# A change to a kernel

A Trainium2 kernel in Tile for eight cores. Each change is traced through the code before it is run; then its result is given, and at the end why.

## The inputs

From the reference program:

~~~python
kernel_name = 'mk_decoder_preln_d1_seqx_r4_75b89a'
~~~

The reference program's inputs, by name, type and shape, before any split over the cores:

~~~text
x: bfloat16 [4, 512, 512]
ctx_1024: bfloat16 [4, 512, 256]
L0_attn_Wq: bfloat16 [512, 2048]
L0_attn_Wk: bfloat16 [512, 128]
L0_attn_Wv: bfloat16 [512, 128]
L0_attn_Wo: bfloat16 [2048, 512]
L0_xattn_in_proj_w: bfloat16 [512, 256]
L0_xattn_conv_w: bfloat16 [512, 1, 4]
L0_xattn_conv_b: bfloat16 [512]
L0_xattn_x_proj_w: bfloat16 [48, 512]
L0_xattn_dt_proj_w: bfloat16 [512, 16]
L0_xattn_dt_proj_b: bfloat16 [512]
L0_xattn_A_log: bfloat16 [512, 16]
L0_xattn_D: bfloat16 [512]
L0_ffn_gate_w: bfloat16 [32, 512]
L0_ffn_gate_bias: bfloat16 [32]
L0_ffn_fc1_w: bfloat16 [256, 512]
L0_ffn_fc2_w: bfloat16 [512, 256]
L0_ffn_w1: bfloat16 [32, 256, 256]
L0_ffn_w2: bfloat16 [32, 256, 256]
L0_ffn_shared_up_w: bfloat16 [1024, 512]
L0_ffn_shared_down_w: bfloat16 [512, 1024]
~~~

## The kernel

This version passes the check below.

~~~python
from contextlib import ExitStack
import numpy as np
import ml_dtypes
import concourse.bass as bass
from concourse import mybir
from concourse.libnrt import get_dma_mask_from_physical, logical_to_physical_core_id
F32 = mybir.dt.float32
BF = mybir.dt.bfloat16
F16 = mybir.dt.float16
AF = mybir.ActivationFunctionType
ALU = mybir.AluOpType
PSUM = bass.MemoryType.PSUM
POOL = mybir.EngineType.Pool
PAIR = ("core_a", "core_b")
ALL = ("core_a", "core_b", "hbm")
SCALE = float(1.0 / np.sqrt(128.0))
def input_shard_spec():
    return {
        "x": (PAIR, None, None),
        "ctx_1024": (PAIR, None, None),
        "L0_ffn_w1": (ALL, None, None),
        "L0_ffn_w2": (ALL, None, None),
        "L0_ffn_shared_up_w": (ALL, None),
        "L0_ffn_shared_down_w": (None, ALL),
    }
def _route(arm, peer):
    src = arm.logical
    dst = src - src % 8 + peer
    ps = logical_to_physical_core_id(src)
    pd = logical_to_physical_core_id(dst)
    return pd % 8, arm.pa.rid, get_dma_mask_from_physical(ps, pd)
def _consts():
    eye = np.eye(128, dtype=np.float32)
    mk = np.zeros((2, 128, 2, 128), np.float32)
    mk[0, :, 0] = eye
    mk[1, :, 1] = eye
    ic = np.zeros((128, 160), np.float32)
    ic[:, 0:128] = eye
    for n in range(32):
        ic[16 + n, 128 + n] = 1
        ic[80 + n, 128 + n] = 1
    return mk, ic
def _sz(dt):
    return 4 if dt == F32 else 2
def kernel(tc, ins, outs):
    nc = tc.nc
    out = outs[0]
    x = ins["x"]
    ctx = ins["ctx_1024"]
    W = {k.split("_", 2)[2] if k.startswith("L0_") else k: v for k, v in ins.items()}
    bf = ml_dtypes.bfloat16
    mk_np, ic_np = _consts()
    hS = nc.sync.partition_id() % 2
    own = bass.ds(hS, 1)
    hV = nc.vector.partition_id() % 2
    ownV = bass.ds(hV, 1)
    with ExitStack() as st:
        P = st.enter_context(tc.tile_pool(name="P", bufs=1))
        PS = st.enter_context(tc.tile_pool(name="PS", bufs=1, space=PSUM))
        DR = st.enter_context(tc.tile_pool(name="DR", bufs=1, space=bass.MemoryType.DRAM))
        nm = [0]
        def T(shape, dt, name, off, bufs=1):
            return P.tile(shape, dt, name=name, tag=name, bufs=bufs, offset=off)
        class Region:
            def __init__(self, base, size):
                self.p, self.end = base, base + size
            def __call__(self, shape, dt, name, bufs=1):
                n = _sz(dt) * int(np.prod(shape[1:]))
                n = (n + 31) // 32 * 32
                off = self.p
                self.p += n * bufs
                assert self.p <= self.end, (name, self.p, self.end)
                if bufs > 1:
                    return lambda: T(shape, dt, name, off, bufs)
                return T(shape, dt, name, off)
        def ps(tag, bufs, shape=(128, 512), dt=F32):
            nm[0] += 1
            return PS.tile(list(shape), dt, name=f"{tag}{nm[0]}", tag=tag, bufs=bufs)
        K = 1024
        base = [0]
        def region(size):
            size = int(size)
            r = base[0]
            base[0] += size
            return r, size
        cst = region(106.75 * K)
        rW, rA, rE, rM, rD, rX = (region(k * K) for k in (16, 16, 27, 10, 24, 8))
        C = Region(*cst)
        every = C([128, 8, 5120], BF, "every")
        gpar = C([128, 2, 2, 128], F32, "gpar")
        xdr = C([112, 512], F32, "xdr")
        gath = nc.dram_tensor("gath", [2, 8, 128, 512], BF).ap()
        cc = st.enter_context(
            tc.collective(
                replica_groups=[list(range(8))],
                shared_outs=[every[:], gpar[:], xdr[:], gath],
                sems=6,
            )
        )
        s_w, s_x, s_g, s_o = cc.sems[0], cc.sems[1], cc.sems[2:4], cc.sems[4:6]
        def cnt(src, dst):
            return bin(get_dma_mask_from_physical(
                logical_to_physical_core_id(src), logical_to_physical_core_id(dst)
            )).count("1")
        def pair_send(dst, srcs, sem, lat):
            for arm in tc.SwitchCoreId([POOL], n=128):
                r = arm.logical % 8
                tp, rid, mask = _route(arm, r ^ 1)
                cc.remote_dma(
                    dst, srcs[r % 2], remote_sem=sem, pid=tp, routing_id=rid, dma_engine_mask=mask
                )
                cc.wait_inc(sem, cnt(arm.logical ^ 1, arm.logical), acquire=[dst], expected_ns=lat)
        A = Region(rD[0] + 4 * K, 28 * K)
        D = Region(*rD)
        xnT = D([128, 4, 512], F16, "xnT")
        E = Region(*rE)
        blk = "(j two p) {0} -> two p j {1}"
        inw = A([128, 2, 256], BF, "inw")
        ctx_sb = A([128, 4, 256], BF, "ctx_sb")
        idc = C([128, 160], BF, "idc")
        xs = C([128, 2, 2, 512], BF, "xs")
        cw = C([128, 2, 4], BF, "cw")
        cb = C([128, 2], BF, "cb")
        xpw = A([48, 2, 128], BF, "xpw")
        dtw = C([128, 2, 112], BF, "dtw")
        dtb = C([128, 2], BF, "dtb")
        dpar = C([128, 2], BF, "dpar")
        alog = C([128, 2, 16], BF, "alog")
        wk = A([128, 4, 128], BF, "wk")
        wv = A([128, 4, 128], BF, "wv")
        nc.vector.memset(dtw[:], 0.0)
        nc.sync.dma_start(out=inw[:], in_=W["in_proj_w"].rearrange("(j two p) d -> two p j d", two=2, p=128)[own])
        nc.scalar.dma_start(out=ctx_sb[:], in_=ctx[0].rearrange("(b p) m -> p b m", p=128))
        nc.scalar.dma_start(out=idc[:], in_=nc.inline_tensor(ic_np.astype(bf), name="c_id")[:, :])
        nc.sync.dma_start(out=cw[:], in_=W["conv_w"].rearrange("(j two p) o t -> two p j (o t)", two=2, p=128)[own])
        nc.sync.dma_start(out=cb[:], in_=W["conv_b"].rearrange("(j two p) -> two p j", two=2, p=128)[own])
        nc.sync.dma_start(out=xpw[:], in_=W["x_proj_w"].rearrange("r (j two p) -> two r j p", two=2, p=128)[own])
        xv = x[0].rearrange("(j two p) d -> p j two d", two=2, p=128)
        for j in range(2):
            nc.scalar.dma_start(out=xs[:, j], in_=xv[:, j])
        dv = W["dt_proj_w"].rearrange("(j two p) r -> two p j r", two=2, p=128)
        nc.sync.dma_start(out=dtw[:, :, 0:16], in_=dv[own])
        nc.sync.dma_start(out=dtb[:], in_=W["dt_proj_b"].rearrange("(j two p) -> two p j", two=2, p=128)[own])
        nc.sync.dma_start(out=alog[:], in_=W["A_log"].rearrange("(j two p) n -> two p j n", two=2, p=128)[own])
        nc.sync.dma_start(out=dpar[:], in_=W["D"].rearrange("(j two p) -> two p j", two=2, p=128)[own])
        nc.sync.dma_start(out=wk[:], in_=W["Wk"].rearrange("(k p) e -> p k e", p=128))
        nc.sync.dma_start(out=wv[:], in_=W["Wv"].rearrange("(k p) e -> p k e", p=128))
        w1n = E([128, 4, 2, 256], BF, "w1n")
        w2n = E([128, 4, 2, 256], BF, "w2n")
        upn = E([128, 4, 128], BF, "upn")
        dnn = E([128, 4, 128], BF, "dnn")
        xn = E([128, 4, 512], F16, "xn")
        gb = C([128, 32], BF, "gb")
        mk = C([128, 2, 128], F32, "mk")
        nc.sync.dma_start(out=w1n[:], in_=W["w1"].rearrange("e (a p) l -> p e a l", p=128))
        nc.sync.dma_start(out=w2n[:], in_=W["w2"].rearrange("e (a p) l -> p e a l", p=128))
        nc.sync.dma_start(out=upn[:], in_=W["shared_up_w"].rearrange("p (k d) -> p k d", k=4))
        nc.sync.dma_start(out=dnn[:], in_=W["shared_down_w"].rearrange("(k p) i -> p k i", p=128))
        WQ = W["Wq"].rearrange("(k p) e -> p k e", p=128)
        def wload(name, slot, src):
            t = T([128, 4, 512], BF, name, slot)
            nc.sync.dma_start(out=t[:], in_=src)
            return t
        WO = W["Wo"].rearrange("(k p) e -> p k e", p=128)
        wqs = [wload(f"wq{k}", rW[0] + 4 * K * k, WQ[:, :, 512 * k : 512 * (k + 1)]) for k in (0, 1)]
        nc.sync.dma_start(out=gb[:], in_=W["gate_bias"][:].unsqueeze(0).to_broadcast([128, 32]))
        nc.sync.dma_start(out=mk[:], in_=nc.inline_tensor(mk_np, name="c_mk")[own])
        idb = idc[:, 0:128]
        idh = C([128, 128], F16, "idh")
        nc.vector.tensor_copy(idh[:], idb)
        idf = C([128, 128], F32, "idf")
        nc.gpsimd.tensor_copy(idf[:], idb)
        cbf = C([128, 2], F32, "cbf")
        nc.vector.tensor_copy(cbf[:], cb[:])
        cwf = C([128, 2, 4], F32, "cwf")
        nc.vector.tensor_copy(cwf[:], cw[:])
        mhalf = C([128, 1], F32, "mhalf")
        nc.vector.memset(mhalf[:], -0.5)
        ctxT = A([128, 2, 512], BF, "ctxT")
        inT = A([128, 2, 256], BF, "inT")
        t = ps("m", 3, (128, 2, 512), BF)
        for m in range(2):
            for b in range(4):
                nc.tensor.transpose(
                    t[:, m, b * 128 : (b + 1) * 128], ctx_sb[:, b, m * 128 : (m + 1) * 128], idb
                )
        nc.scalar.copy(ctxT[:], t[:])
        t = ps("m", 3, (128, 2, 256), BF)
        for m in range(2):
            for b in range(2):
                nc.tensor.transpose(
                    t[:, m, b * 128 : (b + 1) * 128], inw[:, b, m * 128 : (m + 1) * 128], idb
                )
        nc.vector.tensor_copy(inT[:], t[:])
        u = C([128, 2, 512], F32, "u")
        xh = A([128, 2, 515], BF, "xh")
        xl = A([128, 2, 515], BF, "xl")
        nc.gpsimd.memset(xh[:, :, 0:3], 0.0)
        nc.gpsimd.memset(xl[:, :, 0:3], 0.0)
        uh = A([128, 2, 512], BF, "uh")
        ul = A([128, 2, 512], BF, "ul")
        xin = []
        for e in range(2):
            p = ps("m", 3)
            xin.append(p)
            for k in range(2):
                nc.tensor.matmul(
                    p[:], lhsT=inT[:, k, e * 128 : (e + 1) * 128], rhs=ctxT[:, k, :],
                    start=(k == 0), stop=(k == 1),
                )
        diag = A([128, 8, 128], BF, "diag")
        for e in range(2):
            for k in range(4):
                nc.vector.tensor_scalar(
                    diag[:, e * 4 + k, :], idb, cwf[:, e, k : k + 1], None, ALU.mult
                )
        for e in range(2):
            p = xin[e]
            nc.scalar.copy(xh[:, e, 3:515], p[:])
            nc.vector.tensor_tensor(xl[:, e, 3:515], p[:], xh[:, e, 3:515], ALU.subtract)
            q = ps("S", 2)
            i = 0
            for s in (xh, xl):
                for k in range(4):
                    nc.tensor.matmul(
                        q[:], lhsT=diag[:, e * 4 + k, :], rhs=s[:, e, k : k + 512],
                        start=(i == 0), stop=(i == 7),
                    )
                    i += 1
            nc.scalar.activation(u[:, e, :], q[:], AF.Silu, bias=cbf[:, e : e + 1])
            nc.vector.tensor_copy(uh[:, e, :], u[:, e, :])
            nc.vector.tensor_tensor(ul[:, e, :], u[:, e, :], uh[:, e, :], ALU.subtract)
        xpT = A([128, 2, 112], BF, "xpT")
        nc.gpsimd.memset(xpT[:], 0.0)
        t = ps("m", 3, (128, 2, 64), BF)
        for e in range(2):
            nc.tensor.transpose(t[:, e, 0:48], xpw[:, e, :], idb[0:48, 0:48])
        nc.vector.tensor_copy(xpT[:, :, 0:48], t[:, :, 0:48])
        nc.vector.tensor_copy(xpT[:, :, 64:112], t[:, :, 0:48])
        dtT = C([112, 2, 128], BF, "dtT")
        nc.vector.tensor_copy(dtw[:, :, 64:80], dtw[:, :, 0:16])
        t = ps("m", 3, (128, 2, 128), BF)
        for j in range(2):
            nc.tensor.transpose(t[0:112, j, :], dtw[:, j, :], idb)
        nc.vector.tensor_copy(dtT[:], t[0:112, :, :])
        p = ps("m", 3)
        for e in range(2):
            for k, s in enumerate((uh, ul)):
                nc.tensor.matmul(
                    p[0:112, :], lhsT=xpT[:, e, :], rhs=s[:, e, :],
                    start=(e == 0 and k == 0), stop=(e == 1 and k == 1),
                )
        xdp = T([112, 512], F32, "xdp", rW[0] + 8 * K)
        nc.scalar.copy(xdp[:], p[0:112, :])
        pair_send(xdr[:], (xdp[:], xdp[:]), s_x, 5000)
        mine = T([128, 5120], BF, "mine", rM[0])
        for e in range(4):
            t = ps("Sm"[e % 2], 2 + e % 2, (128, 1024), BF)
            for kl in range(2):
                for a in range(2):
                    nc.tensor.transpose(
                        t[:, kl * 256 + a * 128 : kl * 256 + (a + 1) * 128],
                        w1n[:, e, a, kl * 128 : (kl + 1) * 128], idb,
                    )
                    nc.tensor.transpose(
                        t[:, 512 + kl * 256 + a * 128 : 512 + kl * 256 + (a + 1) * 128],
                        w2n[:, e, a, kl * 128 : (kl + 1) * 128], idb,
                    )
            (nc.scalar.copy if e % 2 else nc.vector.tensor_copy)(mine[:, e * 1024 : (e + 1) * 1024], t[:])
        t = ps("m", 3, (128, 1024), BF)
        for k in range(4):
            nc.tensor.transpose(t[:, k * 128 : (k + 1) * 128], upn[:, k, :], idb)
            nc.tensor.transpose(t[:, 512 + k * 128 : 512 + (k + 1) * 128], dnn[:, k, :], idb)
        nc.vector.tensor_copy(mine[:, 4096:5120], t[:])
        fc1T = C([128, 4, 256], BF, "fc1T")
        fc2T = C([128, 2, 512], BF, "fc2T")
        gwT = C([128, 4, 32], BF, "gwT")
        with tc.manual_schedule(engines={mybir.EngineType.SP}):
            for k in (2, 3):
                wqs.append(wload(f"wq{k}", rW[0] + 4 * K * k, WQ[:, :, 512 * k : 512 * (k + 1)]))
            fc1n = T([128, 2, 512], BF, "fc1n", rA[0])
            fc2n = T([128, 4, 256], BF, "fc2n", rA[0] + 2 * K)
            gwn = T([32, 512], BF, "gwn", rA[0] + 4 * K)
            nc.sync.dma_start(out=fc1n[:], in_=W["fc1_w"].rearrange("(a p) d -> p a d", p=128))
            nc.sync.dma_start(out=fc2n[:], in_=W["fc2_w"].rearrange("(a p) d -> p a d", p=128))
            nc.sync.dma_start(out=gwn[:], in_=W["gate_w"][:, :])
            wos = [None, None] + [
                wload(f"wo{k}", rA[0] + k * 4 * K, WO[:, 4 * k : 4 * k + 4, :]) for k in (2, 3)
            ]
            for k in range(2):
                wos[k] = wload(f"wo{k}", rW[0] + 4 * K * k, WO[:, 4 * k : 4 * k + 4, :])
        f_s6 = C([128, 6], F32, "s6", 4)
        f_mv = C([128, 2], F32, "mv", 4)
        f_rs = C([128, 1], F32, "rs", 4)
        def ln_stats(src):
            s6, mv, rs = f_s6(), f_mv(), f_rs()
            nc.vector.bn_stats(s6[:], src)
            nc.vector.bn_aggr(mv[:], s6[:])
            nc.vector.tensor_scalar(mv[:, 1:2], mv[:, 1:2], 1e-5, None, ALU.add)
            nc.gpsimd.tensor_tensor(rs[:], mv[:, 1:2], mhalf[:], ALU.pow)
            return mv, rs
        for b in range(4):
            mv, rs = ln_stats(xs[:, b // 2, b % 2, :])
            nc.vector.tensor_scalar(
                xn[:, b, :], xs[:, b // 2, b % 2, :], mv[:, 0:1], rs[:], ALU.subtract, ALU.mult
            )
            t = ps("m", 3, (128, 4, 128), F16)
            for k in range(4):
                nc.tensor.transpose(t[:, k, :], xn[:, b, k * 128 : (k + 1) * 128], idh[:])
            nc.scalar.copy(xnT[:, :, b * 128 : (b + 1) * 128], t[:])
        xqT = C([128, 4, 2, 128], F16, "xqT")
        for j in range(2):
            nc.vector.tensor_copy(
                xqT[:, :, j : j + 1, :],
                xnT[:].rearrange("p k (j two q) -> p k j two q", j=2, two=2)[:, :, j, ownV, :],
            )
        kT = C([128, 512], F16, "kT")
        p = ps("m", 3)
        for k in range(4):
            nc.tensor.matmul(p[:], lhsT=wk[:, k, :], rhs=xnT[:, k, :], start=(k == 0), stop=(k == 3))
        nc.scalar.copy(kT[:], p[:])
        va = C([128, 4, 129], F16, "va")
        nc.gpsimd.memset(va[:, :, 128:129], 1.0)
        p = ps("m", 3)
        for b in range(4):
            for k in range(4):
                nc.tensor.matmul(
                    p[:, b * 128 : (b + 1) * 128], lhsT=xnT[:, k, b * 128 : (b + 1) * 128],
                    rhs=wv[:, k, :], start=(k == 0), stop=(k == 3),
                )
        nc.vector.tensor_copy(va[:, :, 0:128], p[:].rearrange("p (b e) -> p b e", b=4))
        aexp = C([128, 2, 16], F32, "aexp")
        nc.scalar.activation(aexp[:], alog[:], AF.Exp)
        aneg = C([128, 2, 16], F32, "aneg")
        nc.vector.tensor_scalar(aneg[:], aexp[:], -1.0, None, ALU.mult)
        dtbf = C([128, 2], F32, "dtbf")
        nc.vector.tensor_copy(dtbf[:], dtb[:])
        dpf = C([128, 2], F32, "dpf")
        nc.vector.tensor_copy(dpf[:], dpar[:])
        f_pT = D([128, 4, 512], F16, "pT", 2)
        f_qT = D([128, 2, 256], F16, "qT", 2)
        f_o16 = D([128, 2, 2, 128], F16, "o16", 2)
        f_rc = C([128, 2, 1], F32, "rc", 4)
        oTt = D([128, 16, 256], F16, "oT")
        H = [dict() for _ in range(8)]
        def at_q(hp, a):
            d = H[hp]
            wq = wqs[hp // 2]
            if a == 0:
                d["qp"] = ps("m", 3)
            p = d["qp"]
            for k in range(4):
                c = (hp % 2) * 256 + a * 128
                nc.tensor.matmul(
                    p[:, a * 256 : (a + 1) * 256], lhsT=wq[:, k, c : c + 128],
                    rhs=xqT[:, k, :, :], start=(k == 0), stop=(k == 3),
                )
            if a == 1:
                d["q"] = f_qT()
                nc.scalar.copy(d["q"][:], p[:].rearrange("p (a q) -> p a q", a=2))
        def at_s(hp, t4):
            d = H[hp]
            if t4 == 0:
                d["p"] = f_pT()
            s = ps("S", 2)
            nc.tensor.matmul(
                s[:], lhsT=kT[:, t4 * 128 : (t4 + 1) * 128], rhs=d["q"][:], start=True, stop=True
            )
            nc.scalar.activation(d["p"][:, t4, :], s[:], AF.Exp, scale=SCALE)
        def at_av(hp):
            d = H[hp]
            d["av"] = []
            for qb in range(2):
                av = ps("m", 3, (128, 2, 129))
                for a in range(2):
                    for t4 in range(4):
                        c = a * 256 + qb * 128
                        nc.tensor.matmul(
                            av[:, a, :], lhsT=d["p"][:, t4, c : c + 128], rhs=va[:, t4, :],
                            start=(t4 == 0), stop=(t4 == 3),
                        )
                d["av"].append(av)
        def at_norm(hp):
            d = H[hp]
            d["o"] = f_o16()
            for qb in range(2):
                rc = f_rc()
                av = d["av"][qb]
                nc.vector.reciprocal(rc[:], av[:, :, 128:129])
                nc.vector.tensor_tensor(
                    d["o"][:, qb, :, :], av[:, :, 0:128], rc[:].to_broadcast([128, 2, 128]), ALU.mult
                )
        def at_t(hp):
            d = H[hp]
            t = ps("m", 3, (128, 4, 128), F16)
            for a in range(2):
                for qb in range(2):
                    nc.tensor.transpose(t[:, a * 2 + qb, :], d["o"][:, qb, a, :], idh[:])
            nc.scalar.copy(
                oTt[:, 2 * hp : 2 * hp + 2, :].rearrange("p a q -> p (a q)"),
                t[:].rearrange("p a q -> p (a q)"),
            )
        E2 = Region(*rE)
        f_da = E2([128, 2, 256], F32, "da", 4)
        f_ss = E2([128, 2, 256], F32, "ss", 7)
        f_bs = E2([128, 1, 256], F32, "bs", 3)
        f_yt = lambda: T([128, 2, 256], F32, "yt", rE[0] + 8 * K + 14 * K + 3 * K)
        carry = C([128, 16, 2], F32, "carry")
        U = [dict() for _ in range(32)]
        y = [None, None]
        def lsl(i):
            c = i // 16
            return slice(c * 256, (c + 1) * 256)
        def sc_bc(i):
            u_ = [(0, i), (1, i - 2)]
            u_ = [(k, m) for k, m in u_ if 0 <= m < 32]
            bc = ps("bc", 2, (128, 2, 256))
            for k, m in u_:
                col = 128 + 16 * k + m % 16
                nc.tensor.matmul(
                    bc[:, k, :], lhsT=idc[0:112, col : col + 1].to_broadcast([112, 128]),
                    rhs=xd[:, lsl(m)], start=True, stop=True,
                )
            if i < 32:
                bs = f_bs()
                nc.scalar.copy(bs[:, 0, :], bc[:, 0, :])
                U[i]["bs"] = bs
            if i >= 2:
                U[i - 2]["c"] = bc
        def sc_da(i):
            da = f_da()
            U[i]["da"] = da
            for j in range(2):
                nc.scalar.activation(
                    da[:, j, :], dt[:, j, lsl(i)], AF.Exp, scale=aneg[:, j, i % 16 : i % 16 + 1]
                )
        def sc_db(i):
            ss = f_ss()
            U[i]["s"] = ss
            nc.gpsimd.tensor_tensor(
                ss[:], dtu[:, :, lsl(i)], U[i]["bs"][:].to_broadcast([128, 2, 256]), ALU.mult
            )
        def sc_scan(i):
            ss, da = U[i]["s"], U[i]["da"]
            for j in range(2):
                nc.vector.tensor_tensor_scan(
                    ss[:, j, :], da[:, j, :], ss[:, j, :],
                    0.0 if i < 16 else carry[:, i % 16, j : j + 1], ALU.mult, ALU.add,
                )
        def sc_carry(i):
            if i < 16:
                nc.gpsimd.tensor_copy(carry[:, i, :], U[i]["s"][:, :, 255])
        def sc_mul(i):
            ss = U[i]["s"]
            nc.vector.tensor_tensor(
                ss[:], ss[:], U[i]["c"][:, 1:2, :].to_broadcast([128, 2, 256]), ALU.mult
            )
        def sc_add(i):
            if i % 2:
                nc.gpsimd.tensor_tensor(U[i]["s"][:], U[i - 1]["s"][:], U[i]["s"][:], ALU.add)
        def sc_sum(i):
            if i % 2:
                n = i % 16
                if n == 1:
                    y[i // 16] = ps("y", 1, (128, 2, 256))
                nc.tensor.matmul(
                    y[i // 16][:], lhsT=idf[:], rhs=U[i]["s"][:], start=(n == 1), stop=(n == 15)
                )
        def step(i, extras):
            if i + 2 < 34:
                sc_bc(i + 2)
            if i + 2 < 32:
                sc_da(i + 2)
            if 0 <= i - 1 < 32:
                sc_carry(i - 1)
            if i + 1 < 32:
                sc_db(i + 1)
            if i < 32:
                sc_scan(i)
            if 0 <= i - 2 < 32:
                sc_add(i - 2)
            if 0 <= i - 1 < 32:
                sc_mul(i - 1)
            for f in extras:
                f()
            if 0 <= i - 3 < 32:
                sc_sum(i - 3)
        at_q(0, 0)
        at_q(0, 1)
        for t4 in range(4):
            at_s(0, t4)
        at_q(1, 0)
        at_q(1, 1)
        A2 = Region(*rA)
        x1 = A2([128, 2, 512], F32, "x1")
        z = A2([128, 2, 512], F32, "z")
        x2 = A2([128, 2, 512], F32, "x2")
        f_nb = C([128, 1], F32, "nb", 2)
        OP = [None, None]
        def oproj(qb, lo, hi):
            if lo == 0:
                OP[qb] = ps("m", 3)
            for k in range(lo, hi):
                nc.tensor.matmul(
                    OP[qb][:], lhsT=oTt[:, k, qb * 128 : (qb + 1) * 128], rhs=wos[k // 4][:, k % 4, :],
                    start=(k == 0), stop=(k == 15),
                )
        LS = [None, None]
        def x1_a(qb):
            nc.vector.tensor_tensor(
                x1[:, qb : qb + 1, :], OP[qb][:].unsqueeze(1), xs[:, qb, ownV, :], ALU.add
            )
            LS[qb] = ln_stats(x1[:, qb, :])
        def x1_b(qb):
            mv, rs = LS[qb]
            nb = f_nb()
            nc.vector.tensor_scalar(nb[:], mv[:, 0:1], rs[:], -1.0, ALU.mult, ALU.mult)
            nc.scalar.activation(z[:, qb, :], x1[:, qb, :], AF.Silu, bias=nb[:], scale=rs[:])
        f_g = A2([128, 2, 2, 128], F32, "g", 2)
        YT = [None, None]
        def fin_a(c):
            L = slice(c * 256, (c + 1) * 256)
            YT[c] = yt = f_yt()
            for j in range(2):
                nc.vector.scalar_tensor_tensor(
                    yt[:, j, :], u[:, j, L], dpf[:, j : j + 1], y[c][:, j, :], ALU.mult, ALU.add
                )
        def fin_b(c):
            L = slice(c * 256, (c + 1) * 256)
            G[c] = g = f_g()
            yt = YT[c]
            for j in range(2):
                nc.vector.tensor_tensor(
                    g[:, :, j, :], yt[:, j, :].rearrange("p (r l) -> p r l", r=2),
                    z[:, j, L].rearrange("p (r l) -> p r l", r=2), ALU.mult,
                )
            pair_send(gpar[:, c], (g[:, 1], g[:, 0]), s_g[c], 4000)
        D2 = Region(*rD)
        f_nf = D2([128, 512], F32, "nf", 1)
        f_nh = D2([128, 512], BF, "nh", 1)
        f_nl = D2([128, 512], BF, "nl", 1)
        f_nxT = D2([128, 4, 128], BF, "nxT", 2)
        f_nlT = D2([128, 4, 128], BF, "nlT", 2)
        f_hs = D2([128, 8, 128], BF, "hs", 2)
        f_rl = D2([128, 2, 2, 128], BF, "rl", 3)
        f_rw = D2([128, 2, 2, 128], BF, "rw", 2)
        f_hT = D2([128, 2, 2, 128], BF, "hT", 2)
        f_xl = D2([128, 2, 128], BF, "xlT", 2)
        f_yl = D2([128, 2, 128], BF, "ylT", 2)
        f_ob = D2([128, 512], BF, "ob", 2)
        f_cwT = D2([32, 128], BF, "cwT", 2)
        GS = {k: C([128, n], F32, "g_" + k) for k, n in
              (("ex", 32), ("sc", 32), ("sb", 32), ("m8", 32), ("gs", 8), ("g8", 8), ("pen", 4),
               ("t8", 8), ("ws", 32), ("sum", 1))}
        f_cwb = C([128, 32], BF, "cwb", 2)
        N = [dict(), dict()]
        def h_x2(j, g):
            p = ps("m", 3)
            for c in range(4):
                jj, hh = c // 2, c % 2
                pc = p[:, c * 128 : (c + 1) * 128]
                nc.tensor.matmul(pc, lhsT=g[:, hh, jj, :], rhs=mk[:, hh, :], start=True, stop=False)
                nc.tensor.matmul(pc, lhsT=gpar[:, j, jj, :], rhs=mk[:, 1 - hh, :], start=False, stop=True)
            nc.vector.tensor_tensor(x2[:, j, :], x1[:, j, :], p[:], ALU.add)
            N[j]["ln"] = ln_stats(x2[:, j, :])
        def h_nf(j):
            mv, rs = N[j]["ln"]
            nf, nh = f_nf, f_nh
            nc.vector.tensor_scalar(nf[:], x2[:, j, :], mv[:, 0:1], rs[:], ALU.subtract, ALU.mult)
            nc.scalar.copy(nh[:], nf[:])
        def h_nl(j):
            nc.vector.tensor_tensor(f_nl[:], f_nf[:], f_nh[:], ALU.subtract)
        def h_t(j, which):
            s = (f_nh, f_nl)[which]
            d = (f_nxT, f_nlT)[which]()
            N[j]["nx" if which == 0 else "nl"] = d
            t = ps("m", 3, (128, 4, 128), BF)
            for k in range(4):
                nc.tensor.transpose(t[:, k, :], s[:, k * 128 : (k + 1) * 128], idb)
            nc.scalar.copy(d[:], t[:])
        def h_gate(j):
            lg = ps("m", 3, (128, 32))
            i = 0
            for s in (N[j]["nx"], N[j]["nl"]):
                for k in range(4):
                    nc.tensor.matmul(
                        lg[:], lhsT=s[:, k, :], rhs=gwT[:, k, :], start=(i == 0), stop=(i == 7)
                    )
                    i += 1
            ex = N[j]["ex"] = GS["ex"]
            nc.scalar.activation(ex[:], lg[:], AF.Exp, scale=-1.0)
        def h_route(j):
            ex = N[j]["ex"]
            sc, sb, m8, gs, g8, pen, t8, wsl_, sm = (GS[k] for k in
                ("sc", "sb", "m8", "gs", "g8", "pen", "t8", "ws", "sum"))
            nc.vector.tensor_scalar(ex[:], ex[:], 1.0, None, ALU.add)
            nc.vector.reciprocal(sc[:], ex[:])
            nc.vector.tensor_tensor(sb[:], sc[:], gb[:], ALU.add)
            for q in range(4):
                nc.vector.max(out=m8[:, 8 * q : 8 * q + 8], in_=sb[:, 8 * q : 8 * q + 8])
            nc.vector.memset(gs[:, 4:8], -1e30)
            m83 = m8[:].rearrange("p (a b) -> p a b", a=4)
            nc.vector.tensor_tensor(gs[:, 0:4], m83[:, :, 0], m83[:, :, 1], ALU.add)
            nc.vector.max(out=g8[:], in_=gs[:])
            nc.vector.tensor_scalar(pen[:], gs[:, 0:4], g8[:, 1:2], -1e30, ALU.is_lt, ALU.mult)
            sb3 = sb[:].rearrange("p (a b) -> p a b", a=4)
            nc.vector.tensor_tensor(
                sb3, sb3, pen[:].unsqueeze(2).to_broadcast([128, 4, 8]), ALU.add
            )
            nc.vector.max(out=t8[:], in_=sb[:])
            nc.vector.scalar_tensor_tensor(wsl_[:], sb[:], t8[:, 7:8], sc[:], ALU.is_ge, ALU.mult)
            nc.vector.tensor_reduce(sm[:], wsl_[:], mybir.AxisListType.X, ALU.add)
            nc.vector.reciprocal(sm[:], sm[:])
            cwb = N[j]["cwb"] = f_cwb()
            nc.vector.tensor_scalar(cwb[:], wsl_[:], sm[:], 2.5, ALU.mult, ALU.mult)
        def h_cw(j):
            cwb = N[j]["cwb"]
            t = ps("m", 3, (128, 128), BF)
            nc.tensor.transpose(t[0:32, :], cwb[:], idb)
            cwT = f_cwT()
            nc.vector.tensor_copy(cwT[:], t[0:32, :])
            cwd = DR.tile([32, 128], BF, name=f"cwd{j}", tag=f"cwd{j}")
            nc.sync.dma_start(out=cwd[:], in_=cwT[:])
            cwbc = T([128, 32, 1, 128], BF, f"cwbc{j}", rE[0] if j else rM[0])
            nc.sync.dma_start(
                out=cwbc[:].rearrange("p a b c -> p (a b c)"),
                in_=cwd[:].rearrange("e t -> (e t)").unsqueeze(0).to_broadcast([128, 4096]),
            )
            N[j]["cw"] = cwbc
        def l_lat(j):
            xlT = N[j]["xl"] = f_xl()
            nxT = N[j]["nx"]
            p = ps("m", 3, (128, 2, 128))
            for a in range(2):
                for k in range(4):
                    nc.tensor.matmul(
                        p[:, a, :], lhsT=fc1T[:, k, a * 128 : (a + 1) * 128], rhs=nxT[:, k, :],
                        start=(k == 0), stop=(k == 3),
                    )
            nc.scalar.copy(xlT[:], p[:])
        def l_up(j, i):
            nxT = N[j]["nx"]
            if i == 0:
                N[j]["hs"] = f_hs()
            p = ps("S", 2, (128, 4, 128))
            for a in range(4):
                for k in range(4):
                    nc.tensor.matmul(
                        p[:, a, :], lhsT=every[:, i + a, 4096 + k * 128 : 4096 + (k + 1) * 128],
                        rhs=nxT[:, k, :], start=(k == 0), stop=(k == 3),
                    )
            rl = f_rl()
            r3 = rl[:].rearrange("p a b t -> p (a b) t")
            nc.scalar.activation(r3, p[:], AF.Relu)
            nc.vector.tensor_tensor(N[j]["hs"][:, i : i + 4, :], r3, r3, ALU.mult)
        def l_down(j):
            acc = N[j]["acc"] = ps("m", 3)
            for i in range(8):
                nc.tensor.matmul(
                    acc[:], lhsT=N[j]["hs"][:, i, :], rhs=every[:, i, 4608:5120], start=(i == 0), stop=False
                )
        def e_up(j, ep):
            p = ps("S", 2, (128, 2, 2, 128))
            w = every[:, ep // 2]
            xlT = N[j]["xl"]
            for e2 in range(2):
                o = ((2 * ep + e2) % 4) * 1024
                for a in range(2):
                    for k in range(2):
                        nc.tensor.matmul(
                            p[:, e2, a, :], lhsT=w[:, o + k * 256 + a * 128 : o + k * 256 + (a + 1) * 128],
                            rhs=xlT[:, k, :], start=(k == 0), stop=(k == 1),
                        )
            rl, rw, hT = f_rl(), f_rw(), f_hT()
            nc.scalar.activation(rl[:], p[:], AF.Relu)
            nc.vector.tensor_tensor(
                rw[:], rl[:], N[j]["cw"][:, 2 * ep : 2 * ep + 2].to_broadcast([128, 2, 2, 128]), ALU.mult
            )
            nc.vector.tensor_tensor(hT[:], rw[:], rl[:], ALU.mult)
            N[j][ep] = hT
        def e_down(j, ep):
            w = every[:, ep // 2]
            hT = N[j][ep]
            if ep == 0:
                N[j]["yl"] = ps("m", 3, (128, 2, 128))
            yl = N[j]["yl"]
            for e2 in range(2):
                o = ((2 * ep + e2) % 4) * 1024 + 512
                for b in range(2):
                    for a in range(2):
                        nc.tensor.matmul(
                            yl[:, b, :], lhsT=w[:, o + a * 256 + b * 128 : o + a * 256 + (b + 1) * 128],
                            rhs=hT[:, e2, a, :], start=(ep == 0 and e2 == 0 and a == 0 and b == 0),
                            stop=(ep == 15 and e2 == 1 and a == 1), skip_group_check=True,
                        )
        ov = out.rearrange("b (j two p) d -> j b two p d", two=2, p=128)
        def tail(j):
            acc, yl = N[j]["acc"], N[j]["yl"]
            ylT, ob = f_yl(), f_ob()
            nc.scalar.copy(ylT[:], yl[:])
            for b in range(2):
                nc.tensor.matmul(
                    acc[:], lhsT=ylT[:, b, :], rhs=fc2T[:, b, :], start=False, stop=(b == 1)
                )
            nc.vector.tensor_tensor(ob[:], acc[:], x2[:, j, :], ALU.add)
            for arm in tc.SwitchCoreId([POOL, mybir.EngineType.SP], n=128):
                r = arm.logical % 8
                if r == 0:
                    cc.wait_inc(s_o[j], sum(cnt(arm.logical + q, arm.logical) for q in range(1, 8)), acquire=[gath])
                    nc.sync.dma_start(out=ov[j, 0, 0], in_=ob[:])
                    for q in range(1, 8):
                        nc.sync.dma_start(out=ov[j, q // 2, q % 2], in_=gath[j, q])
                else:
                    tp, rid, mask = _route(arm, 0)
                    cc.remote_dma(
                        gath[j, r], ob[:], remote_sem=s_o[j], pid=tp, routing_id=rid, dma_engine_mask=mask
                    )
        def fc_t(which):
            if which == 0:
                t = ps("m", 3, (128, 4, 256), BF)
                for k in range(4):
                    for a in range(2):
                        nc.tensor.transpose(
                            t[:, k, a * 128 : (a + 1) * 128], fc1n[:, a, k * 128 : (k + 1) * 128], idb
                        )
                nc.vector.tensor_copy(fc1T[:], t[:])
            elif which == 1:
                t = ps("m", 3, (128, 2, 512), BF)
                for k in range(2):
                    for a in range(4):
                        nc.tensor.transpose(
                            t[:, k, a * 128 : (a + 1) * 128], fc2n[:, a, k * 128 : (k + 1) * 128], idb
                        )
                nc.vector.tensor_copy(fc2T[:], t[:])
            else:
                t = ps("m", 3, (128, 4, 32), BF)
                for k in range(4):
                    nc.tensor.transpose(t[:, k, :], gwn[:, k * 128 : (k + 1) * 128], idb[0:32, 0:32])
                nc.scalar.copy(gwT[:], t[:])
        inc = []
        def gather_weights():
            inc.append(cc.remote_dma_broadcast_einops(
                every[:], mine[:], remote_sem=s_w, repeat="R p f -> S p R f"
            ))
        G = [None, None]
        X = {i: [] for i in range(40)}
        def add(i, f, *a):
            X[i].append(lambda: f(*a))
        for i in range(14):
            hp = 1 + i // 2
            if i % 2 == 0:
                add(i, at_s, hp, 0)
                add(i, at_s, hp, 1)
                if hp >= 2:
                    add(i, at_t, hp - 2)
                if hp < 7:
                    if hp == 1:
                        add(i, at_q, hp + 1, 0)
                    add(i, at_q, hp + 1, 1)
            else:
                add(i, at_s, hp, 2)
                add(i, at_s, hp, 3)
                add(i, at_av, hp - 1)
                if hp < 6:
                    add(i, at_q, hp + 2, 0)
                add(i, at_norm, hp - 1)
        b = 14
        add(b, at_t, 6)
        add(b, at_av, 7)
        add(b, at_norm, 7)
        add(b + 1, oproj, 0, 0, 8)
        add(b + 1, at_t, 7)
        add(b + 2, oproj, 0, 8, 16)
        add(b + 2, x1_a, 0)
        add(b + 3, oproj, 1, 0, 8)
        add(b + 3, x1_b, 0)
        add(b + 4, oproj, 1, 8, 16)
        add(b + 4, x1_a, 1)
        add(b + 5, x1_b, 1)
        for k in range(3):
            add(1 + 2 * k, fc_t, k)
        add(2, gather_weights)
        F = max(19, b + 6)
        add(19, fin_a, 0)
        add(F, fin_b, 0)
        F += 3
        add(F, lambda: h_x2(0, G[0]))
        add(F + 1, h_nf, 0)
        add(F + 2, h_nl, 0)
        add(F + 2, h_t, 0, 0)
        add(F + 2, h_t, 0, 1)
        add(F + 3, h_gate, 0)
        add(F + 3, h_route, 0)
        add(F + 3, lambda: cc.wait_inc(s_w, inc[0], acquire=[every[:]]))
        add(F + 3, l_lat, 0)
        add(F + 4, h_cw, 0)
        add(F + 4, l_up, 0, 0)
        add(F + 5, l_up, 0, 4)
        add(F + 6, l_down, 0)
        ne = [0]
        def moe(j):
            ep = ne[0]
            if ep < 16:
                e_up(j, ep)
            if 1 <= ep <= 16:
                e_down(j, ep - 1)
            ne[0] += 1
        for i in range(F + 7, 34):
            add(i, moe, 0)
        with tc.manual_schedule(engines={
            mybir.EngineType.PE, mybir.EngineType.Activation, mybir.EngineType.DVE, POOL,
        }):
            xd32 = A([112, 512], F32, "xd32")
            nc.vector.tensor_tensor(xd32[:], xdp[:], xdr[:], ALU.add)
            xd = C([112, 512], BF, "xd")
            nc.vector.tensor_copy(xd[:], xd32[:])
            nc.vector.tensor_tensor(xd[64:112, :], xd32[64:112, :], xd[64:112, :], ALU.subtract)
            dt = T([128, 2, 512], F32, "dt", rX[0])
            dtu = T([128, 2, 512], F32, "dtu", rX[0] + 4 * K)
            sc_bc(0)
            for j in range(2):
                p = ps("m", 3)
                nc.tensor.matmul(p[:], lhsT=dtT[:, j, :], rhs=xd[:], start=True, stop=True)
                nc.scalar.activation(dt[:, j, :], p[:], AF.Softplus, bias=dtbf[:, j : j + 1])
                nc.vector.tensor_tensor(dtu[:, j, :], dt[:, j, :], u[:, j, :], ALU.mult)
            sc_da(0)
            sc_bc(1)
            sc_da(1)
            sc_db(0)
            for i in range(35):
                step(i, X[i])
            fin_a(1)
            fin_b(1)
            stages = [
                lambda: h_x2(1, G[1]), lambda: h_nf(1), lambda: (h_nl(1), h_t(1, 0)),
                lambda: (h_t(1, 1), l_lat(1)), lambda: (h_gate(1), h_route(1)), lambda: h_cw(1),
            ]
            for q in range(20):
                if ne[0] <= 16:
                    moe(0)
                    if ne[0] == 17:
                        tail(0)
                if q >= 4 and q - 4 < len(stages):
                    stages[q - 4]()
            l_up(1, 0)
            l_up(1, 4)
            l_down(1)
            ne[0] = 0
            for ep in range(17):
                moe(1)
            tail(1)
~~~

## The check

Each version is built for the chip and then run in the instruction-level simulator with its race detector on. The run must end, and the outputs must be finite and agree with the reference within bounds. A version can fail by a data race, a semaphore race, a deadlock, NaN or inf, wrong values, a read of memory that it has not written, or a refusal by the build. The simulator fills memory that was never written with NaN and refuses most reads of bytes that still belong to an earlier tile. Tile gives a tile its slot at its first write; tiles of one tag take their slots in the order in which the code first writes them, while other ready work may be reordered; a deadlock over slots is found when the kernel is built. The race detector takes semaphore waits and drains, with what follows from them, as order. Queue order serves between TensorE's matmuls and transposes, except in the row-tile case below; on another engine it does not order a compute instruction's write after an earlier compute instruction's read, whatever the distance. It also counts as data races, when nothing orders them, two engines on one PSUM bank and 32-partition quadrant, reads included; two matmuls from different row tiles of one tiling mode into one bank and quadrant; and two Pool instructions in which different Q7 cores both read or both write the same 16 partitions, the cores being counted from each operand's start partition. A wait on an engine's compute instruction covers its earlier compute instructions. Most reads of SBUF or PSUM bytes last written under another tensor's name are refused, padding included.

## Change 1, to the kernel above

~~~diff
--- before.py
+++ after.py
@@ -7,6 +7,7 @@
 F32 = mybir.dt.float32
 BF = mybir.dt.bfloat16
 F16 = mybir.dt.float16
+I32 = mybir.dt.int32
 AF = mybir.ActivationFunctionType
 ALU = mybir.AluOpType
 PSUM = bass.MemoryType.PSUM
@@ -340,7 +341,11 @@
         f_pT = D([128, 4, 512], F16, "pT", 2)
         f_qT = D([128, 2, 256], F16, "qT", 2)
         f_o16 = D([128, 2, 2, 128], F16, "o16", 2)
-        f_rc = C([128, 2, 1], F32, "rc", 4)
+        rcs = C([128, 32], F32, "rcs")
+        rbad = C([128, 32], BF, "rbad")
+        rbig = C([128, 32], BF, "rbig")
+        nbad = C([1, 1], I32, "nbad")
+        f_mx = C([128, 1], F32, "mx", 2)
         oTt = D([128, 16, 256], F16, "oT")
         H = [dict() for _ in range(8)]
         def at_q(hp, a):
@@ -384,11 +389,11 @@
             d = H[hp]
             d["o"] = f_o16()
             for qb in range(2):
-                rc = f_rc()
+                rc = rcs[:, 4 * hp + 2 * qb : 4 * hp + 2 * qb + 2].unsqueeze(2)
                 av = d["av"][qb]
-                nc.vector.reciprocal(rc[:], av[:, :, 128:129])
+                nc.vector.reciprocal(rc, av[:, :, 128:129])
                 nc.vector.tensor_tensor(
-                    d["o"][:, qb, :, :], av[:, :, 0:128], rc[:].to_broadcast([128, 2, 128]), ALU.mult
+                    d["o"][:, qb, :, :], av[:, :, 0:128], rc.to_broadcast([128, 2, 128]), ALU.mult
                 )
         def at_t(hp):
             d = H[hp]
@@ -510,6 +515,58 @@
             nc.vector.tensor_tensor(
                 x1[:, qb : qb + 1, :], OP[qb][:].unsqueeze(1), xs[:, qb, ownV, :], ALU.add
             )
+        def at_flag():
+            nc.vector.tensor_scalar(rbig[:], rcs[:], 1.0, None, ALU.is_gt)
+            nc.vector.scalar_tensor_tensor(rbad[:], rcs[:], 2.0**-25, rbig[:], ALU.is_lt, ALU.max)
+            p = ps("m", 3, (128, 32))
+            nc.tensor.matmul(p[0:1, :], lhsT=va[:, 0, 128:129], rhs=rbad[:], start=True, stop=True)
+            nc.vector.tensor_reduce(nbad[:], p[0:1, :], mybir.AxisListType.X, ALU.add)
+        def at_safe():
+            for hp in range(8):
+                d = H[hp]
+                wq = T([128, 4, 256], BF, f"wqr{hp}", rD[0] + 20 * K)
+                nc.scalar.dma_start(out=wq[:], in_=WQ[:, :, 256 * hp : 256 * (hp + 1)])
+                qp = ps("m", 3)
+                for a in range(2):
+                    for k in range(4):
+                        nc.tensor.matmul(
+                            qp[:, a * 256 : (a + 1) * 256], lhsT=wq[:, k, a * 128 : (a + 1) * 128],
+                            rhs=xqT[:, k, :, :], start=(k == 0), stop=(k == 3),
+                        )
+                d["q"] = f_qT()
+                nc.scalar.copy(d["q"][:], qp[:].rearrange("p (a q) -> p a q", a=2))
+                d["p"] = f_pT()
+                for a in range(2):
+                    for qb in range(2):
+                        s = ps("S", 2)
+                        nc.tensor.matmul(
+                            s[:], lhsT=d["q"][:, a, qb * 128 : (qb + 1) * 128], rhs=kT[:],
+                            start=True, stop=True,
+                        )
+                        mx = f_mx()
+                        nc.vector.tensor_reduce(mx[:], s[:], mybir.AxisListType.X, ALU.max)
+                        nc.vector.tensor_scalar(mx[:], mx[:], -SCALE, None, ALU.mult)
+                        pe = T([128, 512], F16, f"pe{hp}{a}{qb}", rD[0] + 22 * K)
+                        nc.scalar.activation(pe[:], s[:], AF.Exp, bias=mx[:], scale=SCALE)
+                        t = ps("m", 3, (128, 4, 128), F16)
+                        for t4 in range(4):
+                            nc.tensor.transpose(t[:, t4, :], pe[:, t4 * 128 : (t4 + 1) * 128], idh[:])
+                        c = a * 256 + qb * 128
+                        nc.vector.tensor_copy(d["p"][:, :, c : c + 128], t[:])
+                at_av(hp)
+                at_norm(hp)
+                at_t(hp)
+            for qb in range(2):
+                oproj(qb, 0, 16)
+                x1_a(qb)
+        def at_check():
+            bad = nc.values_load(
+                nbad[0:1, 0:1], engines=[mybir.EngineType.PE, mybir.EngineType.Activation, mybir.EngineType.DVE],
+                min_val=0, max_val=4096,
+            )
+            with tc.If(bad > 0):
+                at_safe()
+        def x1_s(qb):
             LS[qb] = ln_stats(x1[:, qb, :])
         def x1_b(qb):
             mv, rs = LS[qb]
@@ -772,10 +829,14 @@
         add(b + 1, at_t, 7)
         add(b + 2, oproj, 0, 8, 16)
         add(b + 2, x1_a, 0)
+        add(b + 2, at_flag)
         add(b + 3, oproj, 1, 0, 8)
-        add(b + 3, x1_b, 0)
         add(b + 4, oproj, 1, 8, 16)
         add(b + 4, x1_a, 1)
+        add(b + 4, at_check)
+        add(b + 4, x1_s, 0)
+        add(b + 4, x1_s, 1)
+        add(b + 5, x1_b, 0)
         add(b + 5, x1_b, 1)
         for k in range(3):
             add(1 + 2 * k, fc_t, k)
~~~

### Trace

1. The hunks in order.
 - `I32` is added.
 - Pool C: `rc` (4 slots) is replaced by `rcs` [128,32] F32, `rbad` and `rbig` BF, `nbad` [1,1] I32 and `mx` (2 slots).
 - `at_norm` writes `rcs` columns 4*hp+2*qb and the next one.
 - `x1_a` loses `ln_stats`, which moves to `x1_s`.
 - `at_flag` adds two DVE compares, a matmul into an "m" bank and a reduce into `nbad`.
 - `at_safe` redoes attention with new tiles `wqr{hp}` at `rD[0] + 20 * K` and `pe...` at `rD[0] + 22 * K`. It uses tags "m", "S", `qT`, `pT`, `o16`, and writes `oTt`, `OP`, `x1`.
 - `at_check` loads `nbad` into registers and puts `at_safe` under `tc.If`.
 - The step list moves `x1_b(0)` to step 19 and adds `at_flag` at 16, and `at_check` and both `x1_s` at 18.

2. Does region C still fit? The limit is 106.75 KiB = 109312 bytes.
 - Up to `xdr`: 81920 + 2048 + 2048 = 86016.
 - idc 320, xs 4096, cw 32, cb 32, dtw 448, dtb 32, dpar 32, alog 64, gb 64, mk 1024 bring it to 92160.
 - idh 256, idf 512, cbf, cwf and mhalf 96, u 4096, dtT 512 bring it to 97632.
 - fc1T 2048, fc2T 2048, gwT 256, s6, mv and rs 384 bring it to 102368.
 - xqT 2048, kT 1024, va 1056, aexp and aneg 256, dtbf and dpf 64 bring it to 106816.
 - The new tiles take rcs 128, rbad 64, rbig 64, nbad 32 and mx 64 = 352, giving 107168.
 - carry 128, nb 64, the GS tiles 800, cwb 128 and xd 1024 give 109312.
 The sum equals the limit exactly, and `assert self.p <= self.end` admits equality. Space closes.

3. Are all 32 columns of `rcs` written before `at_flag` reads them? hp=0, qb=0 writes columns 0–1; hp=3, qb=1 writes 14–15; hp=7, qb=1 writes 30–31. `at_norm(7)` is at step 14 and `at_flag` at step 16. `unsqueeze(2)` gives [128,2,1], the shape of `av[:, :, 128:129]`. Closed.

4. Is the flag arithmetic legal? `rbig` and `rbad` are DVE operations on SBUF operands that all start at partition 0. The matmul has lhsT `va[:, 0, 128:129]`, a column of ones in F16, and a BF rhs. F16 against BF already occurs in `oproj`, with `oTt` against `wos`. The output is one partition by 32 columns in one bank. The reduce takes one PSUM input and writes a 4-byte integer to SBUF; the count is at most 4096, exact in fp32. Whether the builder objects to an integer add output is not settled by the printed lines. No fault is shown.

5. Do the "m" slots (3) hold around `at_flag`? `OP[0]` at step 16 is last read by `x1_a(0)`, which comes before `at_flag`. The flag's bank is freed after its reduce. `OP[1]` comes at step 17. In `at_safe`, `qp` is copied out before the four `t` banks, each `t` is copied before the next, then two `av` banks, then the transpose bank. At most three are open. Closed.

6. Where do `wqr` and `pe` lie? Region D starts at `rD[0]` with 24 KiB and is filled in code order:
 - `xnT`: 4*512*2 = 4096, bytes 0–4K.
 - `pT`: 4096 by 2 slots, 4K–12K.
 - `qT`: 1024 by 2, 12K–14K.
 - `o16`: 1024 by 2, 14K–16K.
 - `oT`: 16*256*2 = 8192, 16K–24K.
 A `wqr` tile is 4*256*2 = 2048 bytes at 20K–22K. A `pe` tile is 512*2 = 1024 bytes at 22K–23K. Both lie inside `oT`: `wqr` on bytes 4096–6143, which is heads 8–11, and `pe` on heads 12–13.

7. Is `oT` dead by then? It is one tile, `oTt = D([128, 16, 256], F16, "oT")`, first written by `at_t(0)`. Its accessors include `at_t(hp)` inside the loop of `at_safe`, which writes `oTt[:, 2 * hp : 2 * hp + 2, :]`, and `oproj(qb, 0, 16)` after the loop, which reads k = 0..15. So `oT` is still in use when `wqr0` is first written by the `nc.scalar.dma_start` at hp=0.

8. What does that overlap do? A tile gets its bytes at its first write, once the tiles holding them are released, and a tile's release depends on all its accessors. First trip: `wqr0` needs `oT` released. `oT` is released only after `oproj(1, 0, 16)` in `at_safe`. That read needs `at_t(0)`, which needs `d["o"]`, hence `d["p"]` and `d["q"]`, hence `qp`, hence `wqr0`. The chain closes on itself. At hp=4 or hp=7 the same holds, but the first trip is met first.

9. Could skipping the branch at run time avoid it? `tc.If(bad > 0)` decides at run time, while `at_safe()` is traced in full and slots are assigned when the kernel is built. The cycle is therefore there whatever `nbad` holds. Reordering does not help, since the dependence runs through data, and PE, Activation and DVE are under `tc.manual_schedule` besides. If the bytes were granted anyway, `oproj` would read heads 8–13 from bytes last claimed by `wqr` and `pe`; that would be a later and lesser form of the same fault.

10. The remaining places.
 - `nc.values_load` reads `nbad` after the reduce, on PE, Activation and DVE, which are the engines that `at_safe` uses; its DMA is issued from Activation. How the builder treats `tc.If` inside a manual schedule is not printed.
 - The max in `at_safe` is taken along the free axis of `s`, with queries on the partitions; the bias is -SCALE*max, [128,1]. `pe` is transposed back to keys on partitions, matching `d["p"][:, t4, c : c + 128]`. Sound.
 - `x1_s(0)` and `x1_s(1)` follow `at_check`, `x1_b` follows both, and `fin_b(0)` needs `z` at step 20. The `nb` tag has two slots. Closed.

11. Weighing: the certain fault is the overlap of `wqr0` with the live `oT`, a circular wait over bytes that exists on every schedule and is found during the build. A builder refusal over the integer reduce or the `If` remains only possible. The forecast is a deadlock.

Verdict before the run: it deadlocks (chance of passing: 5 in 100).

### Result

The version was refused by the build.

~~~text
ValueError: Not accumulating in float32! This might be a precision bug. Fix or silence `with nc.allow_low_precision(reason=...):`
~~~

## Trying a fix

The message says that an instruction does not accumulate in float32. The only add reduction in change 1 is `nc.vector.tensor_reduce(nbad[:], p[0:1, :], mybir.AxisListType.X, ALU.add)` in `at_flag`; its output is `nbad`, which is I32. The other reduction with add, into `sm` in `h_route`, writes F32. A repair can sum into F32 and convert afterwards. Region C ends at 109312 bytes, exactly its limit, so another 32-byte tile there would fail the assertion; an `mx` slot is already F32 and is free in `at_flag`. Trace steps 6 to 8 hold a second fault, which this refusal hid: `wqr0` at `rD[0] + 20 * K` and `pe000` at `rD[0] + 22 * K` wait for an `oT` still used by the last `oproj`. Bytes 0 to 4K of D held `xnT`, last read before the attention, and pass to `nf`, `nh` and `nl` only from step 24, so both tiles belong there.

~~~diff
--- before.py
+++ after.py
@@ -521,9 +521,11 @@
             p = ps("m", 3, (128, 32))
             nc.tensor.matmul(p[0:1, :], lhsT=va[:, 0, 128:129], rhs=rbad[:], start=True, stop=True)
-            nc.vector.tensor_reduce(nbad[:], p[0:1, :], mybir.AxisListType.X, ALU.add)
+            cntf = f_mx()
+            nc.vector.tensor_reduce(cntf[0:1, :], p[0:1, :], mybir.AxisListType.X, ALU.add)
+            nc.vector.tensor_copy(nbad[:], cntf[0:1, :])
         def at_safe():
             for hp in range(8):
                 d = H[hp]
-                wq = T([128, 4, 256], BF, f"wqr{hp}", rD[0] + 20 * K)
+                wq = T([128, 4, 256], BF, f"wqr{hp}", rD[0])
                 nc.scalar.dma_start(out=wq[:], in_=WQ[:, :, 256 * hp : 256 * (hp + 1)])
                 qp = ps("m", 3)
@@ -547,5 +549,5 @@
                         nc.vector.tensor_reduce(mx[:], s[:], mybir.AxisListType.X, ALU.max)
                         nc.vector.tensor_scalar(mx[:], mx[:], -SCALE, None, ALU.mult)
-                        pe = T([128, 512], F16, f"pe{hp}{a}{qb}", rD[0] + 22 * K)
+                        pe = T([128, 512], F16, f"pe{hp}{a}{qb}", rD[0] + 2 * K)
                         nc.scalar.activation(pe[:], s[:], AF.Exp, bias=mx[:], scale=SCALE)
                         t = ps("m", 3, (128, 4, 128), F16)
~~~

The sum is now F32 and the copy converts a count of at most 4096 exactly, with no byte added to region C. `wqr` takes bytes 0 to 2K of D and `pe` 2K to 3K, clear of `pT`, which starts at 4K, so the circular wait goes. The open risks are `nc.values_load` and `tc.If` inside the manual schedule, and whether slots and waits carry over the branch. No printed line settles them, so the odds are moderate. Chance of passing: 60 in 100.

The patched version was refused by the build.

~~~text
ValueError: tc.If if_I-1521: instruction I-6856 in arm block tile_context_88_test_kernel_if_I-1521_false executes on engine SP, but the condition value is only available on Activation, DVE, PE — engines without the condition value skip the If's arms entirely, so this work would never execute and anything synchronizing with it would deadlock at the join. Make the condition value available on SP (e.g. values_load(..., engines=...) or alloc_registers(..., engines=...) that include it), or move this work out of the If.
~~~

### A second try, on top of the first

The refusal of the integer sum is gone, and the build no longer stops over slots; another fault that they hid now shows. The message puts instruction I-6856 on SP in the false arm of the `tc.If`, while the condition value exists only on Activation, DVE and PE. Those are the three engines that `nc.values_load` in `at_check` names. The source writes no false arm, and `at_safe` puts nothing on SP, so I-6856 is generated by the build; it is likely the work that brings the DMA counts of the arm without `wqr` loads level with the other arm at the join. An engine without the value skips both arms. A repair can give SP the value. Moving the weight loads out of the `If` would need 16 KiB held for them. No Pool work stands in `at_safe`, so Pool is left out.

~~~diff
--- before.py
+++ after.py
@@ -564,5 +564,6 @@
         def at_check():
             bad = nc.values_load(
-                nbad[0:1, 0:1], engines=[mybir.EngineType.PE, mybir.EngineType.Activation, mybir.EngineType.DVE],
+                nbad[0:1, 0:1],
+                engines=[mybir.EngineType.PE, mybir.EngineType.Activation, mybir.EngineType.DVE, mybir.EngineType.SP],
                 min_val=0, max_val=4096,
             )
~~~

SP now loads `nbad` as the other three do and can enter either arm, so the named instruction has its condition. The loads that SP issues before the branch depend only on earlier work, and `cwd` and `cwbc` come later, so no circular wait is seen. Two risks remain: a generated instruction on Pool that the same check would refuse next, and a race or wrong count at the join that only the run can show. Chance of passing: 66 in 100.

The patched version passed the check.

The run confirms that the whole patched version builds and passes, though it was not run on a chip. The patch cures the fault, and gives up only SP's freedom from the branch. The second try's "no longer stops over slots" overstates: no run had shown such a stop. Its origin for I-6856 was a guess at left-out lines. The move to `rD[0]` was not tested alone, and no output shows which arm ran.

## Why change 1 failed

The first rule comes from the build: the output of a `tensor_reduce` with `ALU.add` has to be float32 unless low precision is allowed explicitly. It judges the dtype, not the size of the count. The Trainium skill gives VectorE fp32 arithmetic, exact for integers below 2^24, so the original sum of at most 4096 would have been right too. Before the change the kernel's only add reduction wrote the F32 tile `sm`.

The second rule also comes from the build: every engine that has an instruction in either arm of a `tc.If` needs the condition value, because an engine without it skips both arms. An arm with nothing in the source can still hold instructions that the build puts there, so a list of engines read off `at_safe` is not enough. The kernel had no `tc.If` before; its `tc.SwitchCoreId` names SP in `tail`, where SP issues the DMAs that write the output.

On a chip. The build refuses this version, so no program exists and nothing reaches a chip.

The trace in hindsight. Step 4 reached the deciding line and let it go: "Whether the builder objects to an integer add output is not settled by the printed lines." It tested exactness, which the rule does not ask about. Step 11 then ranked a refusal as "only possible".

Step 10 took PE, Activation and DVE as "the engines that `at_safe` uses" and only noted that the treatment of `tc.If` was not printed. The second refusal came from that list.

The byte sums of steps 2 and 6 recount correctly, and the overlap in steps 6 to 9 follows from the code. That it would deadlock is likely but was never run: the first refusal came before it, and the first patch had already moved `wqr` and `pe`. The patched version has them on the bytes of `xnT`, whose reads for `xqT`, `kT` and `va` come before `at_safe`.

To carry over. When a change adds a `tensor_reduce` with `ALU.add`, check the dtype of its output tile: unless low precision is allowed explicitly, the build refuses one that is not float32, even for a small count that an integer holds exactly. When it adds a `tc.If`, check that every engine with work in either arm has the condition value. The build may itself put work in an arm, as here on SP, although no line of the arms names that engine.
